# Transformer layer: attention plus top-two routed experts and a shared expert

A Trainium2 kernel in raw Bass, and a series of changes to it. Each change is traced through the code, then its result is given.

The kernel normalises 16 batches of 256 tokens, runs attention on them, and sends each token through a shared expert with a squared ReLU and through two of eight routed experts. Each engine but Pool runs its own copy of `body`, a software pipeline of eight slots. In one body the engines finish batch b - 1, attend for batch b, score batch b + 1 and project batch b + 2. The PE fills PSUM banks such as `pbank`, `fbank` and `tbank`, the scalar and vector engines empty them, Pool scatters tokens to `slots`, and the sync engine moves `Qd` to `Qb` and loads residuals. Nothing but the semaphores orders the engines; each wait counts the increments of earlier batches and steps.

## The inputs

The reference program's inputs, by name, type and shape:

~~~text
L0_attn_x: float32 [16, 256, 128]
L0_attn_qkv_w: float32 [384, 128]
L0_attn_qkv_b: float32 [384]
L0_attn_proj_w: float32 [128, 128]
L0_attn_proj_b: float32 [128]
L0_ffn_W_router: float32 [128, 8]
L0_ffn_W_up: float32 [8, 128, 512]
L0_ffn_W_down: float32 [8, 512, 128]
L0_ffn_W_sh_up: float32 [128, 512]
L0_ffn_W_sh_down: float32 [512, 128]
~~~

## The kernel

This version passes the check below. Parts that the changes do not touch are left out, as marked.

~~~python
from contextlib import ExitStack
import concourse.bass as bass
from concourse import mybir
F32 = mybir.dt.float32
F32R = mybir.dt.float32r
I32 = mybir.dt.int32
ALU = mybir.AluOpType
ACT = mybir.ActivationFunctionType
AX_X = mybir.AxisListType.X
P = 128
B, T, D = 16, 256, 128
NH, HD = 16, 8
GROUPS, LANES = 4, 4
TT = T // P
TILES = B * TT
E, H = 8, 512
HC = H // P
FFNS = E + 1
SCALE = HD ** -0.5
EPS = 1e-5
SLOTS = 8
VW = HD + 1
CHUNK = 4
CHUNKS = TILES // CHUNK
PART = [8, 16, 24]
QLO, KLO = 1, 2
NU = 16
NC = 2
NT = TILES * 2 + E
PAIRS = NT // 2
LATE = FFNS - 4
ROUTED_AT = 6
FILL = {4: ("up", 0), 8: ("up", 1), 15: ("down", 0)}
PREPARE = {(-2, 5): 1, (-2, 6): 2, (-2, 7): 3, (-1, 0): 4, (-1, 2): 5, (-1, 4): 6, (-1, 6): 7}
FINAL = {13: ((12, 5),), 14: ((13, 5),), 15: ((14, 5),), 16: ((15, 5),)}
def build(nc, x, wqkvT, bqkv, wprojT, bproj, w_router, w_up, w_down, w_sup, w_sdown, slots, results, out):
    with ExitStack() as ctx:
        def sb(name, shape, dt=F32):
            return ctx.enter_context(nc.sbuf_tensor(name, shape, dt))
        def bank(name):
            return ctx.enter_context(nc.psum_tensor(name, [P, 512], F32))
        def sem(name):
            return ctx.enter_context(nc.semaphore(name))
        X = sb("X", [P, TILES, D])
# ... lines 45 to 59 left out
        BVP = sb("BVP", [P, 2 * D])
# ... lines 61 to 75 left out
        G = sb("G", [P, 2, 2 * TT, D])
# ... lines 77 to 83 left out
        V = sb("V", [P, 2, TT, NH * VW + 32 - VW + 1])
        PT = sb("PT", [P, 4, 512])
        Mx = sb("Mx", [P, 2, TT, LANES, 2])
        NM = sb("NM", [8, 2, T], F32R)
        OS = sb("OS", [P, 2, 2, T])
        rs = sb("rs", [P, 2, 2 * TT * LANES])
        AN = sb("AN", [P, TT, D])
        AT = sb("AT", [P, T])
        R = sb("R", [P, 2 * T])
# ... lines 93 to 102 left out
        def table(k):
            w = TILES * E
            return Dn[:, LATE:].rearrange("p e c d -> p (e c d)")[:, k * w:k * w + w].rearrange("p (t e) -> p t e", e=E)
# ... lines 106 to 194 left out
        s_out = sem("s_out")
        def wait(eng, s, n):
            if not (isinstance(n, int) and n <= 0):
                eng.wait_ge(s, n)
# ... lines 199 to 221 left out
        def has(p):
            return not isinstance(p, int) or 0 <= p < PAIRS
        def at(b, n):
            return isinstance(b, int) and b == n
        def chunk_at(b, j):
            return PREPARE.get((b, j)) if isinstance(b, int) else None
        def finals(b):
            first = (b - (ROUTED_AT + 1)) * 2
            return FINAL[b] if isinstance(b, int) else ((first, 5), (first + 1, 6))
        block = ctx.enter_context(nc.Block())
        @block.sync
        def _(sp):
            xv = x.rearrange("b (t p) d -> p (b t) d", p=P)
            ov = out.rearrange("b (t p) d -> p (b t) d", p=P)
            def tokens(k, t0, t1):
                sp.dma_start(X[:, t0:t1, :], xv[:, t0:t1, :]).then_inc(s_x[k], 16)
            tokens(0, 0, 4)
            tokens(1, 4, 8)
# ... lines 240 to 249 left out
            def residual(b, r):
                sp.dma_start(xr[:, r, :].rearrange("p (t d) -> p t d", t=TT),
                             xv[:, bass.ds(b * TT, TT), :]).then_inc(s_xrl[r], 16)
            def spread(n, r, done):
                for q in range(LANES):
                    sp.dma_start(Qb[32 * q:32 * q + 32, r, 2 * n:2 * n + 2, q, :].bitcast(F32),
                                 Qd[32 * q:32 * q + 32, 2 * n:2 * n + 2, :].bitcast(F32)).then_inc(done, 16)
            def maxima(n, r, done):
                for q in range(LANES):
                    sp.dma_start(Qb[32 * q:32 * q + 1, r, 2 * n:2 * n + 2, q, :].bitcast(F32),
                                 NM[2 * q:2 * q + 2, n, :].bitcast(F32)).then_inc(done, 16)
            def body(b, r, F, A, N, Q, S):
                if A:
                    sp.wait_ge(s_nm, 2 * b + 2)
                    maxima(1, r, s_nmB)
                if N:
                    sp.wait_ge(s_qk23, 2 * (b + 1) + 1)
                    spread(1, 1 - r, s_qb23)
                    sp.wait_ge(s_nm, 2 * (b + 1) + 1)
                    maxima(0, 1 - r, s_nmA)
                if Q:
                    sp.wait_ge(s_qk01, 2 * (b + 2) + 1)
                    spread(0, r, s_qb01)
                if N:
                    if F:
                        sp.wait_ge(s_res, b)
                    residual(b + 1, 1 - r)
                if S:
                    for c, _ in finals(b):
                        store(c)
            def store(c):
                sp.wait_ge(s_fin, c + 1)
                sp.dma_start(ov[:, bass.ds(c * TT, TT), :], X[:, bass.ds(c * TT, TT), :]).then_inc(s_out, 16)
            def routed():
                sp.wait_ge(s_scat[0], 16 * TILES)
                sp.wait_ge(s_scat[1], 16 * TILES)
                sp.wait_ge(s_cmb, ROUTED_AT + 2)
                def load(q, slot):
                    rows_ = slots[bass.ds(q * 2 * P, 2 * P), :].rearrange("(k p) d -> p k d", p=P)
                    sp.dma_start(xs[:, 2 * slot:2 * slot + 2, :], rows_).then_inc(s_xs[slot], 16)
                def load_next(q, slot):
                    sp.wait_ge(s_xt, q + 1)
                    load(q + 4, slot)
                def store_result(q, r):
                    sp.wait_ge(s_ys, q + 1)
                    rows_ = results[bass.ds(q * 2 * P, 2 * P), :].rearrange("(k p) d -> p k d", p=P)
                    sp.dma_start(rows_, ys[:, 2 * r:2 * r + 2, :]).then_inc(s_yst[r], 16)
# ... lines 297 to 309 left out
            def after(b):
                if b == 1:
                    sp.wait_ge(s_tex, 2)
                    for e in range(LATE - 1, E):
                        sp.dma_start(Dn[:, e + 1], w_down[e].rearrange("(c p) d -> p c d", p=P)).then_inc(s_dn, 16)
# ... lines 315 to 317 left out
        def _(pool):
# ... lines 319 to 340 left out
            def fetch(b, r):
                nc.gpsimd.tensor_copy(xch[:, r, :], xTh[:, b * T:b * T + T].bitcast(F32)).then_inc(s_xc, 1)
                nc.gpsimd.tensor_copy(xcl[:, r, :], xTl[:, b * T:b * T + T].bitcast(F32)).then_inc(s_xc, 1)
            def add_bias(b, r):
                pool.wait_ge(s_xrl[r], 16 * (b // 2 + 1))
                x2 = xr[:, r, :].rearrange("p (t d) -> p t d", t=TT)
                nc.gpsimd.tensor_tensor(x2, x2, BVP[:, D:].unsqueeze(1).to_broadcast([P, TT, D]),
                                        ALU.add).then_inc(s_xrb, 1)
            def dispatch(tiles):
                for t in tiles:
                    r, n = t // TT % 2, t // TT // 2
                    if t % TT == 0 and n:
                        pool.wait_ge(s_scat[r], 64 * n)
                    for k in range(2):
                        pool.indirect_dma_start(
                            out=slots, out_offset=bass.IndirectOffsetOnAxis(ap=pos[:, k, t:t + 1], axis=0),
                            in_=X[:, t, :], in_offset=None).then_inc(s_scat[r], 16)
            def collect(c):
                if c >= 2:
                    pool.wait_ge(s_fin, c - 1)
                for k in range(2):
                    for t in range(TT):
# ... lines 363 to 365 left out
                        ).then_inc(s_G[c % 2], 16)
            def split_upper(experts):
                for e in experts:
                    k = (e - 1) % 2
                    pool.wait_ge(s_u[k], 16 * ((e + 1) // 2))
                    nc.gpsimd.tensor_copy(Uh[:, e, :], raw[k][:]).then_inc(s_uh, 1)
                    pool.wait_ge(s_uh, e + 1)
                    nc.gpsimd.tensor_tensor(Ul[:, e, :], raw[k][:], Uh[:, e, :].bitcast(F32),
                                            ALU.subtract).then_inc(s_ul, 1)
                    if e + 2 < FFNS:
                        pool.wait_ge(s_ul, e + 1)
                        load_upper(e + 2)
            def load_upper(e):
                k = (e - 1) % 2
                pool.dma_start(raw[k][:], w_up[e - 1]).then_inc(s_u[k], 16)
            pool.wait_ge(s_lo, 1)
            fetch(0, 0)
            fetch(1, 1)
            selectors()
            pool.wait_ge(s_ul, 1)
            load_upper(1)
            load_upper(2)
            pool.wait_ge(s_bias, 1)
            shares = {1: range(0, 2), 2: range(2, 10), 3: range(10, 18), 4: range(18, 26), 5: range(26, 32)}
            for b in range(B):
                add_bias(b, b % 2)
                if b + 2 < B:
                    pool.wait_ge(s_up, (b + 1) * NC)
                    if b < CHUNKS * 2 - 2 and b % 2 == 0:
                        pool.wait_ge(s_lo, b // 2 + 2)
                    fetch(b + 2, b % 2)
                if b == 0:
                    split_upper(range(1, 5))
                if b in shares:
                    if b == 1:
                        pool.wait_ge(s_pos, 2)
                        pool.wait_ge(s_zero, 32)
                    dispatch(shares[b])
                if b == 5:
                    split_upper(range(5, 7))
                if b == ROUTED_AT:
                    split_upper(range(7, 9))
                if b == ROUTED_AT + 1:
                    pool.wait_ge(s_yst[0], 8 * PAIRS)
                    pool.wait_ge(s_yst[1], 8 * PAIRS)
                if ROUTED_AT < b < 13:
                    collect(2 * b - 2 * (ROUTED_AT + 1))
                    collect(2 * b - 2 * (ROUTED_AT + 1) + 1)
                if b >= 13:
                    collect(b - 1)
            collect(B - 1)
        @block.scalar
        def _(act):
            def high_part(c):
                act.wait_ge(s_xnT, c + 1)
                nc.scalar.activation(xTh[:, 512 * c:512 * c + 512], tbank[c % 2][:], ACT.Copy).then_inc(s_hi, 1)
            def roots(k, t0, t1):
                act.wait_ge(s_stat, k)
                nc.scalar.activation(nrm[:, 1, t0:t1], nrm[:, 0, t0:t1], ACT.Sqrt).then_inc(s_sq, 1)
            roots(1, 0, 2 * CHUNK)
            high_part(0)
            roots(2, 2 * CHUNK, TILES)
            act.wait_ge(s_bias, 1)
            act.wait_ge(s_u0, 16)
            nc.scalar.activation(Uh[:, 0, :], rawsh, ACT.Copy).then_inc(s_uh, 1)
            def after(b):
                if b == -2:
                    act.wait_ge(s_zs, 1)
                    half = NT * P // 2
                    for k in range(2):
                        act.dma_start(slots[k * half:k * half + half].rearrange("(p t) d -> p t d", p=P),
                                      zeros[:].unsqueeze(1).to_broadcast([P, NT // 2, D])).then_inc(s_zero, 16)
                    for e in range(LATE - 1):
                        act.dma_start(Dn[:, e + 1], w_down[e].rearrange("(c p) d -> p c d", p=P)).then_inc(s_dn, 16)
                if b == -1:
                    act.wait_ge(s_lg, CHUNKS)
                    nc.scalar.activation(table(0).rearrange("p t e -> p (t e)"), obank[:, 0:TILES * E], ACT.Exp,
                                         scale=-1.0).then_inc(s_sig, 1)
            def ffn(b, k):
                if k in FILL and FILL[k][0] == "up":
                    n = FILL[k][1]
                    act.wait_ge(s_up, b * NC + n + 1)
                    wait(act, s_h, b * NC + n)
                    nc.scalar.activation(R[:], fbank[:], ACT.Relu).then_inc(s_r, 1)
                    act.wait_ge(s_r, b * NC + n + 1)
                    wait(act, s_dwn, b)
                    nc.scalar.activation(hT[:, 2 * n:2 * n + 2, :].rearrange("p c m -> p (c m)"), R[:],
                                         ACT.Square).then_inc(s_h, 1)
            def partial(b, r, n, qk, produced, s_t, freed):
                act.wait_ge(produced, 2 * b + qk + 1)
                wait(act, freed[0], freed[1])
                for g in range(2):
                    ins = nc.scalar.activation(tmp[:, qk, g, :], pbank[:, g * T:g * T + T], ACT.Identity,
                                               bias=bias[:, 10 + 4 * qk + 2 * n + g:11 + 4 * qk + 2 * n + g],
                                               scale=bias[:, 8 + qk:9 + qk])
                ins.then_inc(s_t, 1)
            def keep_output(b, n):
                act.wait_ge(s_pv, b * 8 + 4 * n + 4)
                wait(act, s_tr, 2 * b + n - 1)
                nc.scalar.activation(OS[:, n], obank[:].rearrange("p (g q) -> p g q", g=2), ACT.Copy).then_inc(s_os, 1)
            def keep_maxima(b, n, loaded):
                act.wait_ge(s_mt, 2 * b + n + 1)
                wait(act, loaded, 64 * b)
                nc.scalar.activation(NM[:, n, :], wbank[0:8, 0:T], ACT.Copy).then_inc(s_nm, 1)
            def body(b, r, F, A, N, Q, S):
                for j in range(SLOTS):
                    for u in (2 * j, 2 * j + 1):
                        if A:
                            act.wait_ge(s_st, b * NU + u + 1)
                            wait(act, s_pv, b * 8 + j - 1)
                            nc.scalar.activation(PT[:, u % 4, :], tbank[u % 2][:], ACT.Exp, scale=SCALE).then_inc(s_e, 1)
                        if F and u == 2:
                            keep_output(b - 1, 1)
                        if A and u == 10:
                            keep_output(b, 0)
                    if N and j < 2:
                        partial(b + 1, 1 - r, 1, j, s_p23, s_t23, (s_qk01, 2 * (b + 1) + j + 1))
                    if Q and j in (4, 5):
                        partial(b + 2, r, 0, j - 4, s_p01, s_t01, (s_qk23, 2 * (b + 1) + j - 3))
                    if N:
                        ffn(b + 1, 2 * j)
                    if A and j == 0:
                        keep_maxima(b, 1, s_nmB)
                    if F and j == 3:
                        act.wait_ge(s_ant, b)
                        wait(act, s_y, b - 1)
                        nc.scalar.activation(AT[:], wbank[:, 0:T], ACT.Copy).then_inc(s_at, 1)
                    if N and j == 4:
                        keep_maxima(b + 1, 0, s_nmA)
                    if chunk_at(b, j):
                        high_part(chunk_at(b, j))
                    if N:
                        ffn(b + 1, 2 * j + 1)
            def step(p, i, c):
                if has(p + 1):
                    act.wait_ge(s_xt, p + 2)
                    nc.scalar.activation(xrh[:].rearrange("p k d -> p (k d)"), sbank[0][:, 0:2 * P],
                                         ACT.Copy).then_inc(s_xh, 1)
                if has(p):
                    for k in range(2):
                        act.wait_ge(s_ht, p * 2 + (k + 1))
                        nc.scalar.activation(hr[:, k].rearrange("p c m -> p (c m)"), (wbank, fbank)[k][:],
                                             ACT.Square).then_inc(s_hr, 1)
            batches(body, act, after=after, routed=lambda: steps(step, act))
        @block.vector
        def _(dve):
            chain = [0]
            def link(ins):
                chain[0] += 1
                ins.then_inc(s_dve, 1)
                dve.wait_ge(s_dve, chain[0])
            def statistics(t0, t1):
                for t in range(t0, t1):
                    nc.vector.bn_stats(st6[:, t, :], X[:, t, :]).then_inc(s_dve, 1)
                chain[0] += t1 - t0
                dve.wait_ge(s_dve, chain[0])
                for t in range(t0, t1):
                    nc.vector.bn_aggr(mv[:, t, :], st6[:, t, :]).then_inc(s_dve, 1)
                chain[0] += t1 - t0
                dve.wait_ge(s_dve, chain[0])
                nc.vector.tensor_scalar(nrm[:, 0, t0:t1], mv[:, t0:t1, 1], EPS, None, ALU.add).then_inc(s_stat, 1)
            def inverse_roots(k, t0, t1):
                dve.wait_ge(s_sq, k)
                v, y, z, w = (nrm[:, n, t0:t1] for n in range(4))
                link(nc.vector.reciprocal(z, y))
                link(nc.vector.tensor_tensor(w, z, z, ALU.mult))
                link(nc.vector.tensor_tensor(w, w, v, ALU.mult))
                link(nc.vector.tensor_scalar(w, w, -0.5, 1.5, ALU.mult, ALU.add))
                link(nc.vector.tensor_tensor(y, w, z, ALU.mult))
            def standardise(c):
                for t in range(CHUNK * c, CHUNK * c + CHUNK):
                    ins = nc.vector.tensor_scalar(X[:, t, :], X[:, t, :], mv[:, t, 0:1], nrm[:, 1, t:t + 1],
                                                  ALU.subtract, ALU.mult)
                ins.then_inc(s_xn, 1)
            def low_part(c):
                dve.wait_ge(s_hi, c + 1)
                cols = slice(512 * c, 512 * c + 512)
                nc.vector.tensor_tensor(xTl[:, cols], tbank[c % 2][:], xTh[:, cols].bitcast(F32),
                                        ALU.subtract).then_inc(s_lo, 1)
            def prepare(c):
                standardise(c)
                if c >= 2:
                    low_part(c - 1)
            nc.vector.memset(Wqh[:].bitcast(F32), 0.0)
            nc.vector.memset(rows[0:1, 512:2048], 0.0)
            nc.vector.memset(bias[:], 0.0)
            dve.wait_ge(s_x[0], 16)
            dve.wait_ge(s_x[1], 16)
            statistics(0, 2 * CHUNK)
            inverse_roots(1, 0, 2 * CHUNK)
            standardise(0)
            for k in range(4):
# ... lines 558 to 569 left out
                        nc.vector.tensor_copy(o, i)
                for p in PART:
                    o = rows[0:1, 512 + 512 * qk:1024 + 512 * qk].rearrange("p (h c) -> p h c", c=32)[:, :, p:p + 8]
                    nc.vector.tensor_copy(o, rows[0:1, qk * D:(qk + 1) * D].rearrange("p (h d) -> p h d", d=HD))
                p = PART[(QLO, KLO)[qk]]
                m = rows[0:1, 1536 + P * qk:1536 + P * qk + P].rearrange("p (q c) -> p q c", c=32)
                nc.vector.memset(m[:, :, p:p + 8], 1.0)
            nc.vector.memset(rows[0:1, 1024:1536].rearrange("p (h c) -> p h c", c=32)[:, :, 0:1], 1.0)
            nc.vector.memset(rows[0:1, 1792:1920], 1.0).then_inc(s_rows, 1)
            for k in range(2, 5):
                dve.wait_ge(s_x[k], 16)
            statistics(2 * CHUNK, TILES)
            dve.wait_ge(s_bps, 1)
            link(nc.vector.tensor_copy(bias[:, 0:10], wbank[:, 0:10]))
            for qk in range(2):
                nc.vector.tensor_scalar(bias[:, 10 + 4 * qk:14 + 4 * qk], bias[:, 4 * qk:4 * qk + 4],
                                        bias[:, 8 + qk:9 + qk], None, ALU.mult)
            nc.vector.tensor_copy(BVP[:], wbank[:, 128:384]).then_inc(s_bias, 1)
            inverse_roots(2, 2 * CHUNK, TILES)
            dve.wait_ge(s_uh, 1)
            nc.vector.tensor_tensor(Ul[:, 0, :], rawsh, Uh[:, 0, :].bitcast(F32),
                                    ALU.subtract).then_inc(s_ul, 1)
            Xf = X[:].rearrange("p t d -> p (t d)")
            def bc(ap):
                return ap.unsqueeze(2).to_broadcast([P, TILES, E])
            ends = cnt[:, 3, :]
            def choose(j):
                p, work, rest = table(0), table(3), table(4)
                wt = wte[:].unsqueeze(1).to_broadcast([P, TILES, E])
                def best(k, src):
                    link(nc.vector.tensor_reduce(rm[:, k, :], src, AX_X, ALU.max))
                    link(nc.vector.tensor_tensor(work, src, bc(rm[:, k, :]), ALU.is_equal))
                    link(nc.vector.tensor_tensor(work, work, wt, ALU.mult))
                def first(k):
                    link(nc.vector.tensor_reduce(rm[:, 2, :], work, AX_X, ALU.max))
                    link(nc.vector.tensor_tensor(table(1 + k), work, bc(rm[:, 2, :]), ALU.is_equal))
# ... lines 606 to 630 left out
            def place(j):
# ... lines 632 to 634 left out
                def sums(k):
                    a, o = turns[0 if k == 1 else 1 + k % 2], turns[2 - k % 2]
                    step = 1 << (k - 1)
                    nc.vector.tensor_copy(o[:, 0:step], a[:, 0:step])
                    link(nc.vector.tensor_tensor(o[:, step:], a[:, step:], a[:, 0:TILES - step], ALU.add))
# ... lines 640 to 650 left out
                if j == 2:
                    cmp = spot.rearrange("p t e -> p (t e)").rearrange("p (e t) -> p e t", e=E)
                    link(nc.vector.tensor_tensor(cmp, upto[:, TILES - 1, :].unsqueeze(2).to_broadcast([P, E, TILES]),
                                                 thr[:].unsqueeze(1).to_broadcast([P, E, TILES]), ALU.is_gt))
                    link(nc.vector.tensor_reduce(cnt[:, 0, :], cmp, AX_X, ALU.add))
                    for c in range(3):
                        step = 1 << c
                        nc.vector.tensor_copy(cnt[:, c + 1, 0:step], cnt[:, c, 0:step])
                        link(nc.vector.tensor_tensor(cnt[:, c + 1, step:], cnt[:, c, step:], cnt[:, c, 0:E - step], ALU.add))
                    link(nc.vector.tensor_scalar(cnt[:, 4, 1:E], ends[:, 0:E - 1], float(P), None, ALU.mult))
                if j == 3:
                    link(nc.vector.tensor_tensor(spot[:, 1:], before[:, 1:], upto[:, 0:TILES - 1], ALU.add))
                    link(nc.vector.tensor_copy(spot[:, 0:1], before[:, 0:1]))
                    link(nc.vector.tensor_tensor(spot, spot, cnt[:, 4, :].unsqueeze(1).to_broadcast([P, TILES, E]), ALU.add))
                if j in (3, 4):
                    k = j - 3
                    link(nc.vector.tensor_tensor(before, spot, table(1 + k), ALU.mult))
                    link(nc.vector.tensor_reduce(rm[:, 2, :], before, AX_X, ALU.add))
                    nc.vector.tensor_copy(pos[:, k, :], rm[:, 2, :]).then_inc(s_pos, 1)
                    dve.wait_ge(s_pos, k + 1)
                if j == 7:
                    nc.vector.memset(tex[:], 0.0).then_inc(s_tex, 1)
                    dve.wait_ge(s_tex, 1)
                    for e in range(E - 1):
                        link(nc.vector.scalar_tensor_tensor(out=tex[:], in0=tix[:], scalar=ends[0:1, e:e + 1],
                                                            in1=tex[:], op0=ALU.is_ge, op1=ALU.add))
                    nc.vector.tensor_scalar(texi[:], tex[:], 1.0, float(H), ALU.add, ALU.mult).then_inc(s_tex, 1)
            def ffn(b, k, q):
                if k not in FILL:
                    return
                if FILL[k][0] == "down":
                    dve.wait_ge(s_dwn, b + 1)
                    dve.wait_ge(s_xrb, b + 1)
                    y = xr[:, q, :]
                    nc.vector.tensor_tensor(y, fbank[:, 0:T], y, ALU.add).then_inc(s_cmb, 1)
            def split(b, r, n, qk, s_t, done):
                dve.wait_ge(s_t, 2 * b + qk + 1)
                if qk == 0:
                    wait(dve, (s_qb01, s_qb23)[n], 64 * b)
                for g in range(2):
                    dst = Qd[:, 2 * n + g, :] if qk == 0 else Kd[:, r, 2 * n + g, :]
                    ins = nc.vector.scalar_tensor_tensor(
                        out=dst, in0=pbank[:, g * T:g * T + T], scalar=bias[:, 4 * qk + 2 * n + g:4 * qk + 2 * n + g + 1],
                        in1=tmp[:, qk, g, :].bitcast(F32), op0=ALU.add, op1=ALU.subtract)
                ins.then_inc(done, 1)
            def normalise(b, n):
                dve.wait_ge(s_tr, 2 * b + n + 1)
                wait(dve, s_ant, b)
                m = wbank[:].rearrange("p (q h c) -> p q h c", q=TT, c=32)
                nc.vector.reciprocal(rs[:, n, :].rearrange("p (q h c) -> p q h c", q=TT, c=1), m[:, :, :, 8:9]).then_inc(s_rs, 1)
                dve.wait_ge(s_rs, 2 * b + n + 1)
                nc.vector.tensor_tensor(
                    AN[:, :, 64 * n:64 * n + 64].rearrange("p q (h d) -> p q h d", d=HD), m[:, :, :, 0:8],
                    rs[:, n, :].rearrange("p (q h) -> p q h", q=TT).unsqueeze(3).to_broadcast([P, TT, 8, HD]),
                    ALU.mult).then_inc(s_nrm, 1)
            def body(b, r, F, A, N, Q, S):
                for j in range(SLOTS):
                    if chunk_at(b, j):
                        prepare(chunk_at(b, j))
                    if at(b, 0):
                        choose(j)
                    if at(b, 1):
                        place(j)
                    for h in (2 * j, 2 * j + 1):
                        if N:
                            dve.wait_ge(s_s, (b + 1) * NU + h + 1)
                            wait(dve, s_mt, 2 * b + 1 + h // 8)
                            nc.vector.tensor_reduce(Mx[:, h // 8, :, h % 4, (h // 4) % 2],
                                                    sbank[h % 2][:].rearrange("p (q k) -> p q k", q=TT), AX_X, ALU.max,
                                                    negate=True).then_inc(s_mx, 1)
                        if h == 2 * j and N and j in (1, 2):
                            split(b + 1, 1 - r, 1, j - 1, s_t23, s_qk23)
                        if h == 2 * j and Q and j in (5, 6):
                            split(b + 2, r, 0, j - 5, s_t01, s_qk01)
                    if N and j == 3:
                        dve.wait_ge(s_vps, b + 2)
                        nc.vector.tensor_tensor(
                            V[:, 1 - r, :, 0:NH * VW].rearrange("p t (h c) -> p t h c", c=VW)[:, :, :, 0:HD],
                            pbank[:, 0:2 * D].rearrange("p (t h d) -> p t h d", t=TT, d=HD),
                            BVP[:, 0:D].rearrange("p (h d) -> p h d", d=HD).unsqueeze(1).to_broadcast([P, TT, NH, HD]),
                            ALU.add).then_inc(s_v, 1)
                    if N:
                        ffn(b + 1, 2 * j, 1 - r)
                    if F and j == 2:
                        normalise(b - 1, 1)
                    if F and j == 5:
                        dve.wait_ge(s_y, b)
                        dve.wait_ge(s_cmb, b)
                        dve.wait_ge(s_scat[1 - r], (b - 1 - (1 - r)) * 32 + 64)
                        nc.vector.tensor_tensor(Xf[:, bass.ds((b - 1) * TT * D, TT * D)], wbank[:, 0:T],
                                                xr[:, 1 - r, :], ALU.add).then_inc(s_res, 1)
                    if A and j == 6:
                        normalise(b, 0)
                    if S:
                        for c, place_ in finals(b):
                            if place_ == j:
                                finish(c, c % 2 if isinstance(c, int) else j - 5)
                    if N:
                        ffn(b + 1, 2 * j + 1, 1 - r)
            def finish(c, q):
                dve.wait_ge(s_res, c + 1)
                dve.wait_ge(s_G[q], (c // 2 + 1) * 64 if isinstance(c, int) else (c - (0, 1)[q]) * 32 + 64)
                for k in range(2):
                    for t in range(TT):
# ... lines 755 to 763 left out
            def after(b):
                if b == -1:
                    low_part(CHUNKS - 1)
            def step(p, i, c):
                if has(p):
                    for k in range(2):
                        dve.wait_ge(s_hu, p * 2 + (k + 1))
                        nc.vector.tensor_scalar(rr[:, k, :], tbank[k][:], 0.0, None, ALU.max).then_inc(s_rr, 1)
                if has(p + 1):
                    dve.wait_ge(s_xh, p + 2)
                    nc.vector.tensor_tensor(xrl[:].rearrange("p k d -> p (k d)"), sbank[0][:, 0:2 * P],
                                            xrh[:].bitcast(F32).rearrange("p k d -> p (k d)"),
                                            ALU.subtract).then_inc(s_xl, 1)
                if has(p - 1):
                    r = (c - 1) % 2
                    dve.wait_ge(s_yd, p)
                    wait(dve, s_yst[r], i * 32 + (c - 1) // 2 * 16)
                    nc.vector.tensor_copy(ys[:, 2 * r:2 * r + 2, :].rearrange("p k d -> p (k d)"),
                                          pbank[:, 0:2 * D]).then_inc(s_ys, 1)
            batches(body, dve, after=after, routed=lambda: steps(step, dve))
        @block.tensor
        def _(pe):
            def three(o, lh, ll, rh, rl):
                nc.tensor.matmul(o, lh, rl, start=True, stop=False)
                nc.tensor.matmul(o, ll, rh, start=False, stop=False)
                return nc.tensor.matmul(o, lh, rh, start=False, stop=True)
            def transposed(c):
                pe.wait_ge(s_xn, c + 1)
                wait(pe, s_lo, c - 1)
                for t in range(CHUNK):
                    ins = nc.tensor.transpose(tbank[c % 2][:, t * P:t * P + P], X[:, CHUNK * c + t, :], ident[:])
                ins.then_inc(s_xnT, 1)
            def route(c):
                pe.wait_ge(s_lo, c + 1)
                for t in range(CHUNK * c, CHUNK * c + CHUNK):
                    cols = slice(t * P, t * P + P)
                    ins = three(obank[:, t * E:t * E + E], xTh[:, cols], xTl[:, cols], Wrh[:], Wrl[:])
                ins.then_inc(s_lg, 1)
# ... lines 802 to 822 left out
            def ffn(b, k, q):
                if k not in FILL:
                    return
                kind, n = FILL[k]
                if kind == "up":
                    wait(pe, s_r, b * NC + n)
                    if n == 0:
                        wait(pe, s_cmb, b)
                        if isinstance(b, int) and b == 2:
                            pe.wait_ge(s_cntr, 2)
                    for c in range(2):
                        w = slice((2 * n + c) * P, (2 * n + c + 1) * P)
                        ins = three(fbank[:, c * T:c * T + T], Uh[:, 0, w], Ul[:, 0, w], xch[:, q, :], xcl[:, q, :])
                    ins.then_inc(s_up, 1)
                else:
                    pe.wait_ge(s_h, b * NC + 2)
                    for t in range(TT):
                        for c in range(HC):
                            ins = nc.tensor.matmul(fbank[:, t * D:t * D + D], hT[:, c, t * P:t * P + P],
                                                   Dn[:, 0, c, :], start=c == 0, stop=c == HC - 1)
                    ins.then_inc(s_dwn, 1)
            def project(b, r, n, qk, done):
                wait(pe, s_xc, 2 * (b + 1))
                for g in range(2):
                    w = 2 * n + g
                    ins = three(pbank[:, g * T:g * T + T], Wqh[:, qk, w, :], Wql[:, qk, w, :], xch[:, r, :], xcl[:, r, :])
                ins.then_inc(done, 1)
            def turn(b, n):
                pe.wait_ge(s_os, 2 * b + n + 1)
                for t in range(TT):
                    for g in range(2):
                        ins = nc.tensor.transpose(wbank[:, (2 * t + g) * P:(2 * t + g) * P + P],
                                                  OS[:, n, g, t * P:t * P + P], ident[:])
                ins.then_inc(s_tr, 1)
# ... lines 857 to 862 left out
            def values(b, j, r):
                g, kt = j // 2, j % 2
                pe.wait_ge(s_e, b * NU + 2 * j + 2)
                if j == 0:
                    pe.wait_ge(s_v, b + 1)
                    wait(pe, s_os, 2 * b)
                if j == 4:
                    pe.wait_ge(s_os, 2 * b + 1)
                for q in range(LANES):
                    ins = nc.tensor.matmul(obank[32 * q:32 * q + 32, (g % 2) * T:(g % 2) * T + T],
                                           V[:, r, kt, (4 * g + q) * VW:(4 * g + q) * VW + 32],
                                           PT[:, (2 * j + q // 2) % 4, (q % 2) * T:(q % 2) * T + T],
                                           start=kt == 0, stop=kt == 1)
                ins.then_inc(s_pv, 1)
            def body(b, r, F, A, N, Q, S):
                for j in range(SLOTS):
                    if at(b, -1) and j == 0:
                        pe.wait_ge(s_qz, 1)
                        pe.wait_ge(s_vz, 5)
                        pe.wait_ge(s_w[4], 16)
                        pe.wait_ge(s_ul, 1)
                        pe.wait_ge(s_dn0, 16)
                    if at(b, 0) and j == 1:
                        pe.wait_ge(s_sig, 1)
                    if A:
                        if j == 0:
# ... lines 889 to 891 left out
                        for u in (2 * j, 2 * j + 1):
                            g, kt, half = u // 4, (u // 2) % 2, u % 2
                            wait(pe, s_e, b * NU + u - 1)
                            nc.tensor.matmul(tbank[u % 2][:], Kd[:, r, g, kt * P:kt * P + P],
                                             Qb[:, r, g, 2 * half:2 * half + 2, :], start=True, stop=True).then_inc(s_st, 1)
                    for h in (2 * j, 2 * j + 1):
                        if N:
                            g, q = h // 4, h % 4
                            if h == 0:
                                pe.wait_ge(s_qk01, 2 * (b + 1) + 2)
                                pe.wait_ge(s_qb01, 64 * (b + 2))
                            if h == 8:
                                pe.wait_ge(s_qk23, 2 * (b + 1) + 2)
                                pe.wait_ge(s_qb23, 64 * (b + 2))
                            wait(pe, s_mx, (b + 1) * NU + h - 1)
                            for t in range(TT):
                                ins = nc.tensor.matmul(sbank[h % 2][:, t * T:t * T + T],
# ... lines 909 to 913 left out
                    if N and j == 0:
                        wait(pe, s_qk01, 2 * (b + 1) + 2)
                        project(b + 1, 1 - r, 1, 0, s_p23)
                    if N and j == 1:
                        pe.wait_ge(s_qk23, 2 * (b + 1) + 1)
                        project(b + 1, 1 - r, 1, 1, s_p23)
                    if N and j == 2:
                        pe.wait_ge(s_qk23, 2 * (b + 1) + 2)
                        for t in range(TT):
                            ins = three(pbank[:, t * D:t * D + D], xch[:, 1 - r, t * P:t * P + P],
# ... lines 924 to 929 left out
                    if Q and j == 5:
                        pe.wait_ge(s_qk01, 2 * (b + 2) + 1)
                        project(b + 2, r, 0, 1, s_p01)
                    if A and j == 0:
                        pe.wait_ge(s_nm, 2 * b + 1)
                        wait(pe, s_nrm, 2 * b - 1)
                        turn_max(b, 1)
                    if F and j == 2:
# ... lines 938 to 959 left out
                                                   start=True, stop=True)
                        ins.then_inc(s_y, 1)
                    if A and j == 6:
                        if F:
                            pe.wait_ge(s_res, b)
                        elif N:
                            pe.wait_ge(s_nm, 2 * b + 3)
                        turn(b, 0)
                    if chunk_at(b, j):
                        transposed(chunk_at(b, j))
                        route(chunk_at(b, j) - 1)
                    if j == 0 and F:
                        values(b - 1, 7, 1 - r)
                    if j and A:
                        values(b, j - 1, r)
                    if N:
                        ffn(b + 1, 2 * j + 1, 1 - r)
            experts = [[pe.alloc_register(f"expert{r}{k}") for k in range(2)] for r in range(2)]
            Uhf, Ulf = (w[:].rearrange("p e h -> p (e h)") for w in (Uh, Ul))
            Dnf = Dn[:].rearrange("p e c d -> p (e c d)")
            def step(p, i, c):
                now, last = experts[c % 2], experts[(c - 1) % 2]
                def start(reg):
                    return pe.snap(reg, min_val=H, max_val=E * H)
                if has(p):
                    pe.wait_ge(s_xl, p + 1)
                    wait(pe, s_rr, p * 2)
                    for k in range(2):
                        cols = bass.ds(start(now[k]), H)
                        three(tbank[k][:], xrh[:, k, :], xrl[:, k, :], Uhf[:, cols], Ulf[:, cols]).then_inc(s_hu, 1)
                if has(p + 1):
                    pe.wait_ge(s_xs[(c + 1) % 4], i * 16 + ((c + 1) // 4 + 1) * 16)
                    for k in range(2):
                        ins = nc.tensor.transpose(sbank[0][:, k * P:k * P + P], xs[:, (c + 1) % 4 * 2 + k, :], ident[:])
                    ins.then_inc(s_xt, 1)
                if has(p - 1):
                    wait(pe, s_ys, p - 1)
                    for k in range(2):
                        pe.wait_ge(s_hr, p * 2 + (k - 1))
                        at = start(last[k])
                        for m in range(HC):
                            ins = nc.tensor.matmul(pbank[:, k * D:k * D + D], hr[:, k, m, :],
                                                   Dnf[:, bass.ds(at + m * D, D)], start=m == 0, stop=m == HC - 1)
                    ins.then_inc(s_yd, 1)
                if has(p + 1):
                    pe.reg_load(last, texi[0:1, bass.ds(p * 2 + 2, 2)])
                if has(p):
                    for k in range(2):
                        pe.wait_ge(s_rr, p * 2 + (k + 1))
                        for m in range(HC):
                            ins = nc.tensor.transpose((wbank, fbank)[k][:, m * P:m * P + P],
                                                      rr[:, k, m * P:m * P + P], ident[:])
                        ins.then_inc(s_ht, 1)
            def routed():
                pe.wait_ge(s_mx, (ROUTED_AT + 2) * NU)
                pe.wait_ge(s_e, (ROUTED_AT + 1) * NU)
                pe.wait_ge(s_qk01, 2 * (ROUTED_AT + 2) + 2)
                pe.wait_ge(s_nrm, 2 * ROUTED_AT + 1)
                pe.wait_ge(s_r, (ROUTED_AT + 2) * NC)
                pe.wait_ge(s_cmb, ROUTED_AT + 2)
                pe.wait_ge(s_tex, 2)
                pe.wait_ge(s_ul, FFNS)
# ... lines 1022 to 1031 left out
def kernel(L0_attn_x, L0_attn_qkv_w, L0_attn_qkv_b, L0_attn_proj_w, L0_attn_proj_b, L0_ffn_W_router,
# ... lines 1033 to 1044 left out
    args = [nc.dram_tensor(n, a.shape, F32, kind="ExternalInput").ap() for n, a in arrays.items()]
    out = nc.dram_tensor("out_0", (B, T, D), F32, kind="ExternalOutput").ap()
    slots = nc.dram_tensor("slots", (NT * P, D), F32, kind="Internal").ap()
    results = nc.dram_tensor("results", (NT * P, D), F32, kind="Internal").ap()
# ... lines 1049 to 1051 left out
~~~

## The check

Each version is built for the chip and then run in the instruction-level simulator with its race detector on. The run must end, and the outputs must be finite and agree with the reference within bounds. A version can fail by a data race (a PSUM bank conflict among them), a semaphore race, a deadlock, NaN or inf, wrong values, a read of memory that it has not written, or a refusal by the build. The simulator fills memory that was never written with NaN and refuses most reads of bytes that still belong to an earlier tile.

## Change 1, to the kernel above

This one passes the check and is taken as given; later changes start from it.

~~~diff
--- before.py
+++ after.py
@@ -447,10 +447,6 @@
                     act.wait_ge(s_up, b * NC + n + 1)
                     wait(act, s_h, b * NC + n)
                     nc.scalar.activation(R[:], fbank[:], ACT.Relu).then_inc(s_r, 1)
-                    act.wait_ge(s_r, b * NC + n + 1)
-                    wait(act, s_dwn, b)
-                    nc.scalar.activation(hT[:, 2 * n:2 * n + 2, :].rearrange("p c m -> p (c m)"), R[:],
-                                         ACT.Square).then_inc(s_h, 1)
             def partial(b, r, n, qk, produced, s_t, freed):
                 act.wait_ge(produced, 2 * b + qk + 1)
                 wait(act, freed[0], freed[1])
@@ -678,7 +674,13 @@
             def ffn(b, k, q):
                 if k not in FILL:
                     return
-                if FILL[k][0] == "down":
+                kind, n = FILL[k]
+                if kind == "up":
+                    dve.wait_ge(s_r, b * NC + n + 1)
+                    wait(dve, s_dwn, b)
+                    nc.vector.tensor_tensor(hT[:, 2 * n:2 * n + 2, :].rearrange("p c m -> p (c m)"), R[:], R[:],
+                                            ALU.mult).then_inc(s_h, 1)
+                else:
                     dve.wait_ge(s_dwn, b + 1)
                     dve.wait_ge(s_xrb, b + 1)
                     y = xr[:, q, :]
~~~

## Change 2, on top of change 1

~~~diff
--- before.py
+++ after.py
@@ -386,7 +386,7 @@
             load_upper(1)
             load_upper(2)
             pool.wait_ge(s_bias, 1)
-            shares = {1: range(0, 2), 2: range(2, 10), 3: range(10, 18), 4: range(18, 26), 5: range(26, 32)}
+            shares = {2: range(0, 8), 3: range(8, 16), 4: range(16, 24), 5: range(24, 32)}
             for b in range(B):
                 add_bias(b, b % 2)
                 if b + 2 < B:
@@ -395,16 +395,16 @@
                         pool.wait_ge(s_lo, b // 2 + 2)
                     fetch(b + 2, b % 2)
                 if b == 0:
-                    split_upper(range(1, 5))
+                    split_upper(range(1, 4))
+                if b == 1:
+                    split_upper(range(4, 7))
+                if b == ROUTED_AT:
+                    split_upper(range(7, 9))
                 if b in shares:
-                    if b == 1:
+                    if b == 2:
                         pool.wait_ge(s_pos, 2)
                         pool.wait_ge(s_zero, 32)
                     dispatch(shares[b])
-                if b == 5:
-                    split_upper(range(5, 7))
-                if b == ROUTED_AT:
-                    split_upper(range(7, 9))
                 if b == ROUTED_AT + 1:
                     pool.wait_ge(s_yst[0], 8 * PAIRS)
                     pool.wait_ge(s_yst[1], 8 * PAIRS)
@@ -720,17 +720,17 @@
                             nc.vector.tensor_reduce(Mx[:, h // 8, :, h % 4, (h // 4) % 2],
                                                     sbank[h % 2][:].rearrange("p (q k) -> p q k", q=TT), AX_X, ALU.max,
                                                     negate=True).then_inc(s_mx, 1)
-                        if h == 2 * j and N and j in (1, 2):
-                            split(b + 1, 1 - r, 1, j - 1, s_t23, s_qk23)
-                        if h == 2 * j and Q and j in (5, 6):
-                            split(b + 2, r, 0, j - 5, s_t01, s_qk01)
-                    if N and j == 3:
+                    if N and j < 2:
+                        split(b + 1, 1 - r, 1, j, s_t23, s_qk23)
+                    if N and j == 2:
                         dve.wait_ge(s_vps, b + 2)
                         nc.vector.tensor_tensor(
                             V[:, 1 - r, :, 0:NH * VW].rearrange("p t (h c) -> p t h c", c=VW)[:, :, :, 0:HD],
                             pbank[:, 0:2 * D].rearrange("p (t h d) -> p t h d", t=TT, d=HD),
                             BVP[:, 0:D].rearrange("p (h d) -> p h d", d=HD).unsqueeze(1).to_broadcast([P, TT, NH, HD]),
                             ALU.add).then_inc(s_v, 1)
+                    if Q and j in (4, 5):
+                        split(b + 2, r, 0, j - 4, s_t01, s_qk01)
                     if N:
                         ffn(b + 1, 2 * j, 1 - r)
                     if F and j == 2:
~~~

Pool regroups its `dispatch` shares and `split_upper` ranges over the batches, and the vector engine runs `split` and the `V` addition in other slots. Two things are to be checked: whether Pool can issue the scatters behind each `s_scat` wait without needing the `s_res` increment that follows that wait, and whether each moved `split` gets its `s_t23` or `s_t01` without a later vector instruction.

`dispatch` issues two scatters per tile, each adding 16, and tiles 0 and 1 count on `s_scat[0]`. In body 1, with `r` = 1, the vector engine's slot 5 waits for `s_scat[1 - r]` at 0 * 32 + 64 = 64, all four scatters of those tiles. The addition behind this wait gives the first `s_res`.

The new `shares` put tiles 0 and 1 into Pool's batch 2, which begins with `add_bias(2, 0)`. That waits for `s_xrl[0]` at 16 * (2 // 2 + 1) = 32. The first 16 belong to batch 0; the next come from `residual(2, 0)`, which the sync engine issues in body 1 behind `sp.wait_ge(s_res, b)`, a wait for 1. The vector engine waits for Pool, Pool for the sync engine, and the sync engine for the vector engine's unissued addition.

The moved `split` calls add nothing to this. `s_t23` comes from `partial` in slots 0 and 1 and `s_t01` from `partial` in slots 4 and 5, whose `freed` counts are raised by earlier `split` calls. The circle through `s_scat[0]` leaves every engine parked.

Verdict: it deadlocks.

Result: the version deadlocked.

~~~text
DeadlockException: Deadlock detected!
simulate(): machine quiescent with 7 timeline(s) still parked — deadlock:
  Core 0: DVE waits for PL, PL waits for SP, SP waits for DVE.
  The program has branches, so an instruction said to be still to come may never run.
  Core 0: DVE is stuck at I-2937 (TensorTensor, kernel.py:742): s_scat0 (Sem142) is 0 and must be >= 64. PL I-680 (DMACopy, kernel.py:355) would add 16, but comes 6 instructions after I-671, where PL is stuck; 31 more instructions would add to it.
  Core 0: PL is stuck at I-671 (TensorTensor, kernel.py:347): s_xr0 (Sem164) is 16 and must be >= 32. SP I-128 (DMACopy, kernel.py:251) would add 16, but SP is stuck at it; 3 more instructions would add to it.
[cut]
~~~

## Change 3, on top of change 1

~~~diff
--- before.py
+++ after.py
@@ -424,7 +424,6 @@
                 nc.scalar.activation(nrm[:, 1, t0:t1], nrm[:, 0, t0:t1], ACT.Sqrt).then_inc(s_sq, 1)
             roots(1, 0, 2 * CHUNK)
             high_part(0)
-            roots(2, 2 * CHUNK, TILES)
             act.wait_ge(s_bias, 1)
             act.wait_ge(s_u0, 16)
             nc.scalar.activation(Uh[:, 0, :], rawsh, ACT.Copy).then_inc(s_uh, 1)
@@ -465,6 +464,10 @@
                 nc.scalar.activation(NM[:, n, :], wbank[0:8, 0:T], ACT.Copy).then_inc(s_nm, 1)
             def body(b, r, F, A, N, Q, S):
                 for j in range(SLOTS):
+                    if chunk_at(b, j):
+                        high_part(chunk_at(b, j))
+                        if chunk_at(b, j) == 1:
+                            roots(2, 2 * CHUNK, TILES)
                     for u in (2 * j, 2 * j + 1):
                         if A:
                             act.wait_ge(s_st, b * NU + u + 1)
@@ -488,8 +491,6 @@
                         nc.scalar.activation(AT[:], wbank[:, 0:T], ACT.Copy).then_inc(s_at, 1)
                     if N and j == 4:
                         keep_maxima(b + 1, 0, s_nmA)
-                    if chunk_at(b, j):
-                        high_part(chunk_at(b, j))
                     if N:
                         ffn(b + 1, 2 * j + 1)
             def step(p, i, c):
@@ -539,6 +540,12 @@
                 nc.vector.tensor_tensor(xTl[:, cols], tbank[c % 2][:], xTh[:, cols].bitcast(F32),
                                         ALU.subtract).then_inc(s_lo, 1)
             def prepare(c):
+                if c == 1:
+                    for k in range(2, 5):
+                        dve.wait_ge(s_x[k], 16)
+                    statistics(2 * CHUNK, TILES)
+                if c == 2:
+                    inverse_roots(2, 2 * CHUNK, TILES)
                 standardise(c)
                 if c >= 2:
                     low_part(c - 1)
@@ -572,16 +579,12 @@
                 nc.vector.memset(m[:, :, p:p + 8], 1.0)
             nc.vector.memset(rows[0:1, 1024:1536].rearrange("p (h c) -> p h c", c=32)[:, :, 0:1], 1.0)
             nc.vector.memset(rows[0:1, 1792:1920], 1.0).then_inc(s_rows, 1)
-            for k in range(2, 5):
-                dve.wait_ge(s_x[k], 16)
-            statistics(2 * CHUNK, TILES)
             dve.wait_ge(s_bps, 1)
             link(nc.vector.tensor_copy(bias[:, 0:10], wbank[:, 0:10]))
             for qk in range(2):
                 nc.vector.tensor_scalar(bias[:, 10 + 4 * qk:14 + 4 * qk], bias[:, 4 * qk:4 * qk + 4],
                                         bias[:, 8 + qk:9 + qk], None, ALU.mult)
             nc.vector.tensor_copy(BVP[:], wbank[:, 128:384]).then_inc(s_bias, 1)
-            inverse_roots(2, 2 * CHUNK, TILES)
             dve.wait_ge(s_uh, 1)
             nc.vector.tensor_tensor(Ul[:, 0, :], rawsh, Uh[:, 0, :].bitcast(F32),
                                     ALU.subtract).then_inc(s_ul, 1)
@@ -731,6 +734,8 @@
                             pbank[:, 0:2 * D].rearrange("p (t h d) -> p t h d", t=TT, d=HD),
                             BVP[:, 0:D].rearrange("p (h d) -> p h d", d=HD).unsqueeze(1).to_broadcast([P, TT, NH, HD]),
                             ALU.add).then_inc(s_v, 1)
+                    if Q and j in (4, 5):
+                        split(b + 2, r, 0, j - 4, s_t01, s_qk01)
                     if N:
                         ffn(b + 1, 2 * j, 1 - r)
                     if F and j == 2:
@@ -878,6 +883,8 @@
                 ins.then_inc(s_pv, 1)
             def body(b, r, F, A, N, Q, S):
                 for j in range(SLOTS):
+                    if chunk_at(b, j):
+                        transposed(chunk_at(b, j))
                     if at(b, -1) and j == 0:
                         pe.wait_ge(s_qz, 1)
                         pe.wait_ge(s_vz, 5)
@@ -968,7 +975,6 @@
                             pe.wait_ge(s_nm, 2 * b + 3)
                         turn(b, 0)
                     if chunk_at(b, j):
-                        transposed(chunk_at(b, j))
                         route(chunk_at(b, j) - 1)
                     if j == 0 and F:
                         values(b - 1, 7, 1 - r)
~~~

The second group's statistics and roots move into `prepare` and the scalar slots, `transposed` and `high_part` move to slot heads, and a `split` call is inserted at slots 4 and 5. Two things are to be checked: whether `s_stat` and `s_sq` order `roots` between `statistics` and `inverse_roots`, and whether `s_qk01` rises per batch by exactly what its waiters count.

`statistics(2 * CHUNK, TILES)` runs in `prepare(1)`, body -2 slot 5, and raises `s_stat` to 2. `roots` follows `high_part(1)` in that slot, waits for the 2 and raises `s_sq` to 2, which `inverse_roots` awaits in slot 6. That order holds.

Each `split` call raises its semaphore once, and waiters count two on `s_qk01` per batch. The vector engine now makes four calls: slot 4 with `qk` 0, slot 5 with 0 and then 1, slot 6 with 1. For batch 0, slot 4 writes `Qd` and brings `s_qk01` to 1, so the sync engine's `spread(0, r, s_qb01)` starts DMAs that read `Qd`.

The first slot 5 call then writes `Qd` again. Its `s_t01` count of 1 is already met, and `wait(dve, (s_qb01, s_qb23)[n], 64 * b)` emits nothing for `b` = 0. The `s_dve` waits in `statistics` separate the two vector writes, but nothing separates the write from the DMA reads. The same instruction also reads `pbank`, which that early count released to the next projection; this second fault can be met no earlier.

Verdict: it fails with a data race.

Result: the version failed with a data race.

~~~text
RaceCondition: Single-core race (core 0)
WRITE(Qd) without proper synchronization with prior op READ(Qd) that updates s_qb01 to 16, but this WRITE only waited on s_qb01 >= 0. The prior op is SDMA packets on HWDGE queue of SP (qSPDynamicHW) engines 0,1,2,3,4,5,6,7,8,9,10,11,12,13,14,15 (#12 on engine 0).
Prior Instruction I-66 :  SP DMACopy wait:S[s_qk01]>=1 out=[dt.float32@Qb_set:[[8192, 32], [1024, 2], [1, 256]]] in=[dt.float32@Qd_set:[[1024, 32], [256, 2], [1, 256]]] queue=qSPDynamicHW mode=Copy oob_is_err=True cce_op=AluOpType.bypass single_packet=False ant_dge_precooked=False  update:S[s_qb01]+=16
[cut]
~~~

## Change 4, on top of change 1

~~~diff
--- before.py
+++ after.py
@@ -424,7 +424,6 @@
                 nc.scalar.activation(nrm[:, 1, t0:t1], nrm[:, 0, t0:t1], ACT.Sqrt).then_inc(s_sq, 1)
             roots(1, 0, 2 * CHUNK)
             high_part(0)
-            roots(2, 2 * CHUNK, TILES)
             act.wait_ge(s_bias, 1)
             act.wait_ge(s_u0, 16)
             nc.scalar.activation(Uh[:, 0, :], rawsh, ACT.Copy).then_inc(s_uh, 1)
@@ -465,6 +464,10 @@
                 nc.scalar.activation(NM[:, n, :], wbank[0:8, 0:T], ACT.Copy).then_inc(s_nm, 1)
             def body(b, r, F, A, N, Q, S):
                 for j in range(SLOTS):
+                    if chunk_at(b, j):
+                        high_part(chunk_at(b, j))
+                        if chunk_at(b, j) == 1:
+                            roots(2, 2 * CHUNK, TILES)
                     for u in (2 * j, 2 * j + 1):
                         if A:
                             act.wait_ge(s_st, b * NU + u + 1)
@@ -488,8 +491,6 @@
                         nc.scalar.activation(AT[:], wbank[:, 0:T], ACT.Copy).then_inc(s_at, 1)
                     if N and j == 4:
                         keep_maxima(b + 1, 0, s_nmA)
-                    if chunk_at(b, j):
-                        high_part(chunk_at(b, j))
                     if N:
                         ffn(b + 1, 2 * j + 1)
             def step(p, i, c):
@@ -539,6 +540,12 @@
                 nc.vector.tensor_tensor(xTl[:, cols], tbank[c % 2][:], xTh[:, cols].bitcast(F32),
                                         ALU.subtract).then_inc(s_lo, 1)
             def prepare(c):
+                if c == 1:
+                    for k in range(2, 5):
+                        dve.wait_ge(s_x[k], 16)
+                    statistics(2 * CHUNK, TILES)
+                if c == 2:
+                    inverse_roots(2, 2 * CHUNK, TILES)
                 standardise(c)
                 if c >= 2:
                     low_part(c - 1)
@@ -572,16 +579,12 @@
                 nc.vector.memset(m[:, :, p:p + 8], 1.0)
             nc.vector.memset(rows[0:1, 1024:1536].rearrange("p (h c) -> p h c", c=32)[:, :, 0:1], 1.0)
             nc.vector.memset(rows[0:1, 1792:1920], 1.0).then_inc(s_rows, 1)
-            for k in range(2, 5):
-                dve.wait_ge(s_x[k], 16)
-            statistics(2 * CHUNK, TILES)
             dve.wait_ge(s_bps, 1)
             link(nc.vector.tensor_copy(bias[:, 0:10], wbank[:, 0:10]))
             for qk in range(2):
                 nc.vector.tensor_scalar(bias[:, 10 + 4 * qk:14 + 4 * qk], bias[:, 4 * qk:4 * qk + 4],
                                         bias[:, 8 + qk:9 + qk], None, ALU.mult)
             nc.vector.tensor_copy(BVP[:], wbank[:, 128:384]).then_inc(s_bias, 1)
-            inverse_roots(2, 2 * CHUNK, TILES)
             dve.wait_ge(s_uh, 1)
             nc.vector.tensor_tensor(Ul[:, 0, :], rawsh, Uh[:, 0, :].bitcast(F32),
                                     ALU.subtract).then_inc(s_ul, 1)
@@ -720,17 +723,17 @@
                             nc.vector.tensor_reduce(Mx[:, h // 8, :, h % 4, (h // 4) % 2],
                                                     sbank[h % 2][:].rearrange("p (q k) -> p q k", q=TT), AX_X, ALU.max,
                                                     negate=True).then_inc(s_mx, 1)
-                        if h == 2 * j and N and j in (1, 2):
-                            split(b + 1, 1 - r, 1, j - 1, s_t23, s_qk23)
-                        if h == 2 * j and Q and j in (5, 6):
-                            split(b + 2, r, 0, j - 5, s_t01, s_qk01)
-                    if N and j == 3:
+                    if N and j < 2:
+                        split(b + 1, 1 - r, 1, j, s_t23, s_qk23)
+                    if N and j == 2:
                         dve.wait_ge(s_vps, b + 2)
                         nc.vector.tensor_tensor(
                             V[:, 1 - r, :, 0:NH * VW].rearrange("p t (h c) -> p t h c", c=VW)[:, :, :, 0:HD],
                             pbank[:, 0:2 * D].rearrange("p (t h d) -> p t h d", t=TT, d=HD),
                             BVP[:, 0:D].rearrange("p (h d) -> p h d", d=HD).unsqueeze(1).to_broadcast([P, TT, NH, HD]),
                             ALU.add).then_inc(s_v, 1)
+                    if Q and j in (4, 5):
+                        split(b + 2, r, 0, j - 4, s_t01, s_qk01)
                     if N:
                         ffn(b + 1, 2 * j, 1 - r)
                     if F and j == 2:
@@ -878,6 +881,8 @@
                 ins.then_inc(s_pv, 1)
             def body(b, r, F, A, N, Q, S):
                 for j in range(SLOTS):
+                    if chunk_at(b, j):
+                        transposed(chunk_at(b, j))
                     if at(b, -1) and j == 0:
                         pe.wait_ge(s_qz, 1)
                         pe.wait_ge(s_vz, 5)
@@ -968,7 +973,6 @@
                             pe.wait_ge(s_nm, 2 * b + 3)
                         turn(b, 0)
                     if chunk_at(b, j):
-                        transposed(chunk_at(b, j))
                         route(chunk_at(b, j) - 1)
                     if j == 0 and F:
                         values(b - 1, 7, 1 - r)
~~~

The second group's statistics and roots move into the chunk slots, `transposed` and `high_part` move to slot heads, and `split` and the `V` addition change slots. Two things are to be checked: whether `s_stat`, `s_sq`, `s_xn` and `s_xnT` can all advance in the new engine orders, and whether each moved `split` reads `pbank` and `tmp` only while they hold its projection.

In body -2, slot 5, `prepare(1)` runs `statistics`, which brings `s_stat` to 2, and then `standardise(1)` on tiles 4 to 7 with first-group roots, which brings `s_xn` to 2. `transposed(1)` heads the PE's slot, needs only that count and brings `s_xnT` to 2. `high_part(1)` and `roots` then run, and `s_sq` reaches 2. `inverse_roots` awaits it in slot 6, ahead of `standardise(2)`. Later, `low_part(c - 1)` needs `s_hi` at c, from the previous chunk's slot. No count depends on a later step.

`split` waits for `s_t23` or `s_t01` at `2 * b + qk + 1`, raised after `partial` wrote `tmp[:, qk]` from the matching projection. `pbank` is refilled for `qk` 1 only after the `qk` 0 `split` has counted, and for the `V` matmuls only after `s_qk23` reaches `2 * (b + 1) + 2`. `partial` rewrites a `tmp` plane only after its `freed` count, which is the `split` of the same `qk` in the other pair. Each pair has two calls per batch, so the counts match, and the slot 2 `V` addition waits for `s_vps`. `Kd` and `V` are rewritten behind counts that the PE raises after its last reads of the old contents.

Verdict: it passes the check.

Result: the version passed the check.

## Change 5, on top of change 1

~~~diff
--- before.py
+++ after.py
@@ -654,12 +654,12 @@
                         nc.vector.tensor_copy(cnt[:, c + 1, 0:step], cnt[:, c, 0:step])
                         link(nc.vector.tensor_tensor(cnt[:, c + 1, step:], cnt[:, c, step:], cnt[:, c, 0:E - step], ALU.add))
                     link(nc.vector.tensor_scalar(cnt[:, 4, 1:E], ends[:, 0:E - 1], float(P), None, ALU.mult))
-                if j == 3:
+                if j == 4:
                     link(nc.vector.tensor_tensor(spot[:, 1:], before[:, 1:], upto[:, 0:TILES - 1], ALU.add))
                     link(nc.vector.tensor_copy(spot[:, 0:1], before[:, 0:1]))
                     link(nc.vector.tensor_tensor(spot, spot, cnt[:, 4, :].unsqueeze(1).to_broadcast([P, TILES, E]), ALU.add))
-                if j in (3, 4):
-                    k = j - 3
+                if j in (5, 6):
+                    k = j - 5
                     link(nc.vector.tensor_tensor(before, spot, table(1 + k), ALU.mult))
                     link(nc.vector.tensor_reduce(rm[:, 2, :], before, AX_X, ALU.add))
                     nc.vector.tensor_copy(pos[:, k, :], rm[:, 2, :]).then_inc(s_pos, 1)
@@ -720,17 +720,17 @@
                             nc.vector.tensor_reduce(Mx[:, h // 8, :, h % 4, (h // 4) % 2],
                                                     sbank[h % 2][:].rearrange("p (q k) -> p q k", q=TT), AX_X, ALU.max,
                                                     negate=True).then_inc(s_mx, 1)
-                        if h == 2 * j and N and j in (1, 2):
-                            split(b + 1, 1 - r, 1, j - 1, s_t23, s_qk23)
-                        if h == 2 * j and Q and j in (5, 6):
-                            split(b + 2, r, 0, j - 5, s_t01, s_qk01)
-                    if N and j == 3:
+                    if N and j < 2:
+                        split(b + 1, 1 - r, 1, j, s_t23, s_qk23)
+                    if N and j == 2:
                         dve.wait_ge(s_vps, b + 2)
                         nc.vector.tensor_tensor(
                             V[:, 1 - r, :, 0:NH * VW].rearrange("p t (h c) -> p t h c", c=VW)[:, :, :, 0:HD],
                             pbank[:, 0:2 * D].rearrange("p (t h d) -> p t h d", t=TT, d=HD),
                             BVP[:, 0:D].rearrange("p (h d) -> p h d", d=HD).unsqueeze(1).to_broadcast([P, TT, NH, HD]),
                             ALU.add).then_inc(s_v, 1)
+                    if Q and j in (4, 5):
+                        split(b + 2, r, 0, j - 4, s_t01, s_qk01)
                     if N:
                         ffn(b + 1, 2 * j, 1 - r)
                     if F and j == 2:
@@ -878,6 +878,8 @@
                 ins.then_inc(s_pv, 1)
             def body(b, r, F, A, N, Q, S):
                 for j in range(SLOTS):
+                    if chunk_at(b, j):
+                        transposed(chunk_at(b, j))
                     if at(b, -1) and j == 0:
                         pe.wait_ge(s_qz, 1)
                         pe.wait_ge(s_vz, 5)
@@ -968,7 +970,6 @@
                             pe.wait_ge(s_nm, 2 * b + 3)
                         turn(b, 0)
                     if chunk_at(b, j):
-                        transposed(chunk_at(b, j))
                         route(chunk_at(b, j) - 1)
                     if j == 0 and F:
                         values(b - 1, 7, 1 - r)
~~~

The later steps of `place` shift to slots 4 through 6, `split` and the `V` addition change slots, and `transposed` moves to the slot head. Two things are to be checked: whether both `s_pos` increments come before any vector wait on an `s_scat` count that `dispatch` must supply, and whether each moved `split` gets its `s_t23` or `s_t01` without a later vector instruction.

`place` runs at the head of each slot of body 1. With `k = j - 5` the first `s_pos` increment falls in slot 5 and the second in slot 6. Later in slot 5, under `F and j == 5`, the vector engine waits for `s_scat[1 - r]`. With `b` = 1 and `r` = 1 that is `s_scat[0]` at 0 * 32 + 64 = 64.

Those 64 are the scatters of tiles 0 and 1, two tiles times two times 16. `shares` gives them to Pool's batch 1, where `pool.wait_ge(s_pos, 2)` stands ahead of `dispatch`. At that moment `s_pos` has been raised once. Pool waits for the slot 6 increment, the vector engine cannot reach slot 6 without the scatters, and `s_res` behind its wait never rises for the PE and the sync engine.

The moved `split` calls hold. `s_t23` comes from `partial` in slots 0 and 1 and `s_t01` from `partial` in slots 4 and 5. Their `freed` counts come from earlier `split` calls, and the slot 5 call stands ahead of the `s_scat` wait. The circle between Pool and the vector engine remains.

Verdict: it deadlocks.

Result: the version deadlocked.

~~~text
DeadlockException: Deadlock detected!
simulate(): machine quiescent with 9 timeline(s) still parked — deadlock:
  Core 0: DVE waits for PL, PL waits for DVE.
  The program has branches, so an instruction said to be still to come may never run.
  Core 0: DVE is stuck at I-2931 (TensorTensor, kernel.py:742): s_scat0 (Sem142) is 0 and must be >= 64. PL I-662 (DMACopy, kernel.py:355) would add 16, but comes 2 instructions after I-659, where PL is stuck; 31 more instructions would add to it.
  Core 0: PL is stuck at I-659 (EventSemaphore, just before kernel.py:355): s_pos (Sem141) is 1 and must be >= 2. DVE I-2936 (TensorCopy, kernel.py:665) would add 1, but comes 3 instructions after I-2931, where DVE is stuck.
[cut]
~~~
